# A change to a kernel

A Trainium2 kernel in raw Bass for eight cores. Each change is traced through the code before it is run; then its result is given, and at the end why.

## The inputs

From the reference program:

~~~python
kernel_name = 'mk_sandwich_d2_jaxref_r8_2bdd86'
~~~

The reference program's inputs, by name, type and shape, before any split over the cores:

~~~text
L0_attn_x: float32 [8, 512, 128]
L0_attn_Wq: float32 [128, 128]
L0_attn_gq: float32 [128]
L0_attn_bq: float32 [128]
L0_attn_Wk: float32 [128, 128]
L0_attn_gk: float32 [128]
L0_attn_bk: float32 [128]
L0_attn_Wv: float32 [128, 128]
L0_attn_gv: float32 [128]
L0_attn_bv: float32 [128]
L0_attn_Wp: float32 [128, 128]
L0_attn_bp: float32 [128]
L0_ffn_gate_w: float32 [16, 128]
L0_ffn_w1: float32 [16, 64, 128]
L0_ffn_w2: float32 [16, 128, 64]
L0_ffn_sfc1: float32 [256, 128]
L0_ffn_sfc2: float32 [256, 128]
L0_ffn_sfc3: float32 [128, 256]
L1_attn_W_Q: float32 [128, 128]
L1_attn_W_K: float32 [128, 128]
L1_attn_W_V: float32 [128, 128]
L1_attn_W_K_prime: float32 [128, 128]
L1_attn_W_O: float32 [128, 128]
L1_attn_alpha: float32 []
L1_ffn_wqkv: float32 [2, 128, 1536]
L1_ffn_q_scale: float32 [2, 64]
L1_ffn_k_scale: float32 [2, 64]
L1_ffn_wo: float32 [2, 512, 128]
L1_ffn_ln_g: float32 [2, 128]
L1_ffn_ln_b: float32 [2, 128]
L1_ffn_w1: float32 [2, 128, 682]
L1_ffn_b1: float32 [2, 682]
L1_ffn_w2: float32 [2, 341, 128]
L1_ffn_b2: float32 [2, 128]
~~~

## The kernel

This version passes the check below. Parts that the changes do not touch are left out, as marked.

~~~python
from contextlib import ExitStack
import numpy as np
import concourse.bass as bass
from concourse import mybir
ALU = mybir.AluOpType
ACT = mybir.ActivationFunctionType
AX = mybir.AxisListType
F32 = mybir.dt.float32
F32R = mybir.dt.float32r
BF16 = mybir.dt.bfloat16
U32 = mybir.dt.uint32
P = 128
B, N, D = 8, 512, 128
T = N // P
# ... lines 15 to 20 left out
EXPERTS, HID_E, SHARED = 16, 64, 256
UNITS = SHARED // P + EXPERTS * HID_E // P
HEADS, HD = 16, 8
G = HEADS // 4
LAYERS, LH, LD = 2, 8, 64
# ... lines 26 to 30 left out
def build(nc, x, wl0, gb, bp, gate, ew_a, ew_u, ew_d, wl1, alpha, wqkv, qks, wo, lngb, fw1, fb1, fw2, fb2,
          c_mat, c_sel, c_band, c_small, c_rot, c_place, out):
    ctx = ExitStack()
    with ctx:
# ... lines 35 to 38 left out
        ps = ctx.enter_context(nc.psum_tensor("ps", [P, 8, 512], F32))
        arena = ctx.enter_context(nc.sbuf_tensor("arena", [P, 8192], F32))
        arena2 = ctx.enter_context(nc.sbuf_tensor("arena2", [P, TILES * (D + 1)], F32))
# ... lines 42 to 50 left out
        bp_sb = sb("bp_sb", [P, D])
        gate_sb = sb("gate_sb", [P, EXPERTS])
        wa_sb = sb("wa_sb", [P, UNITS, P])
        wu_sb = sb("wu_sb", [P, 2, P])
        wd_sb = sb("wd_sb", [P, UNITS, D])
        w1_sb = sb("w1_sb", [P, 5, D])
# ... lines 57 to 68 left out
        ident, shift, carry, blocks = (mats[:, i, :] for i in range(4))
# ... lines 70 to 95 left out
        sig = part(2048, 3, N, arena=arena2)
        x_in = sb("x_in", [P, T, D])
        xa = sb("xa", [P, T, D])
        xb = sb("xb", [P, T, D])
        xc = xa
        o_rows = sb("o_rows", [P, T, D])
        xn = sb("xn", [P, T, D])
        xT = sb("xT", [P, N])
        hT = sb("hT", [P, N])
        y = x_in
        ln_st = sb("ln_st", [P, T, 6])
        ln_mv = sb("ln_mv", [P, T, 2])
        ln_ve = sb("ln_ve", [P, T])
        ln_rs = sb("ln_rs", [P, T])
# ... lines 110 to 123 left out
        act_h = sb("act_h", [P, 2, N])
        hid = sb("hid", [P, 2, N])
        cov = hid[:, 1, 0:D + 1]
        vv, vvw = hid[:, 0, 0:D], hid[:, 0, D:2 * D]
# ... lines 128 to 138 left out
        att = o_rows
# ... lines 140 to 151 left out
        rows_of = (y, o_rows, y)
# ... lines 153 to 164 left out
        s_w = {use: signal(f"s_w_{use}") for use in ("norm", "moe", "staged", "heads", "local")}
# ... lines 166 to 172 left out
        p_var = signal("p_var")
# ... lines 174 to 186 left out
        n_aff = signal("n_aff")
        s_var = signal("s_var")
        s_rstd = signal("s_rstd")
        s_rows = signal("s_rows")
        s_turned = signal("s_turned")
        s_cols = signal("s_cols")
        s_vone = signal("s_vone")
        a_var = signal("a_var")
        a_rstd = signal("a_rstd")
        a_rows = signal("a_rows")
# ... lines 197 to 204 left out
        s_oput = signal("s_oput")
# ... lines 206 to 212 left out
        s_silu = signal("s_silu")
        s_hid = signal("s_hid")
        s_down = signal("s_down")
# ... lines 216 to 225 left out
        s_amax = signal("s_amax")
# ... lines 227 to 235 left out
        s_lout = signal("s_lout")
        l_qkv = signal("l_qkv")
        l_sq = signal("l_sq")
# ... lines 239 to 271 left out
        LOADS = {
            "norm": [(gb_sb[:], gb), (bp_sb[:], bp)],
            "moe": [(gate_sb[:], gate), (sel_f, c_sel), (wa_sb[:], ew_a), (wu_sb[:], ew_u), (wd_sb[:], ew_d)],
            "staged": [(band_f, c_band), (rot_in, c_rot), (qks_sb[:], qks), (place_in, c_place),
                       (alpha_sb[:, 0:1], alpha)],
            "heads": [(w1_sb[:], wl1)],
# ... lines 278 to 281 left out
        LOADED = {use: 16 * len(loads) for use, loads in LOADS.items()}
# ... lines 283 to 291 left out
        KINDS = (1, 0, 2)
        TERMS = ((0, 0, 1), (0, 1, 0), (0, 1, 0))
# ... lines 294 to 302 left out
        HALF_AT = dict(turn_rows=(-20, -4), shift=(16, 43), turn_normed=(25, 51), up0=(26, 54), up1=(30, 56),
                       up2=(32, 57), down0=(36, 59), down1=(44, 63), down2=(45, 63),
                       copy_rows=(-21, 1), copy_normed=(27, 49), gelu0=(30, 57), gelu1=(39, 60), gelu2=(43, 62),
                       moments=(18, 36), normed=(20, 44), hid0=(26, 53), hid1=(28, 54), hid2=(35, 56),
                       bias=(34, 51), rows=(37, 62), last_moments=(52, 63), last_normed=(52, 66), last_added=(57, 79),
                       rstd=(18, 38), last_rstd=(61, 79))
# ... lines 309 to 330 left out
        def tiles_before(k):
            return T * (k - 1) if k <= 2 else 2 * T + 2 * (k - 3)
# ... lines 333 to 335 left out
        def _(sp):
            def store_out():
                for h in range(2):
                    half = slice(2 * h, 2 * h + 2)
                    sp.wait_ge(s_final, h + 1)
                    sp.dma_start(out_rows[:, half, :], xc[:, half, :]).then_inc(s_out, 16)
            sp.dma_start(x_in[:, :, :], x[:, 0:T, :]).then_inc(p_own, 16)
# ... lines 343 to 345 left out
            for use, loads in LOADS.items():
                for dst, src in loads:
                    sp.dma_start(dst, src).then_inc(s_w[use], 16)
            def spread(g, kind):
                dst = q_max[:, g, :] if kind == 0 else kk[:, g, kind - 1, :]
                for r in range(3):
                    src = (near, left)[TERMS[kind][r]]
                    sp.dma_start(dst[r:P:4, :].bitcast(F32), src[32 * g:32 * g + 32, kind, :].bitcast(F32))\
# ... lines 354 to 370 left out
        def _(pool):
# ... lines 372 to 375 left out
            pool.wait_ge(p_var, 1)
            pool.tensor_tensor(ln_rs[:, :], ln_ve[:, :], half_neg[:, 0:T], ALU.pow).then_inc(p_rstd, 1)
            for c in range(CHUNKS):
                r = slice(c * CHUNK, (c + 1) * CHUNK)
                pool.wait_ge(p_var, c + 2)
                pool.tensor_tensor(r_rs[:, r], r_ve[:, r], half_neg[:, 0:CHUNK], ALU.pow)
                pool.drain()
                pool.tensor_tensor(r_nm[:, r], r_mv[:, r, 0], r_rs[:, r], ALU.mult)
                pool.drain()
                pool.tensor_scalar(r_nm[:, r], r_nm[:, r], -1.0, None, ALU.mult).then_inc(p_rstd, 1)
            pool.wait_ge(n_var, 1)
# ... lines 387 to 392 stand in the diff
                pool.wait_ge(a_var, k)
                pool.tensor_tensor((ln_rs, ln_rs2)[k - 1][:, :], ln_ve[:, :], half_neg[:, 0:T], ALU.pow).then_inc(a_rstd, 1)
            pool.wait_ge(s_w["staged"], LOADED["staged"])
            pool.wait_ge(s_disp, 1)
            pool.memset(mx[:, :, :, :].bitcast(F32), 0.0)
            pool.tensor_copy(ident_r[:, :], ident)
            pool.tensor_copy(place[:, :, :], place_in[:, :, :])
            pool.memset(q_max[:, :, :].bitcast(F32), 0.0)
            for a in range(2):
                pool.tensor_copy(kk[:, :, a, :], k_ones[:, a:a + 1].unsqueeze(2).to_broadcast([P, G, N]))
            pool.drain()
# ... lines 404 to 406 left out
            pool.tensor_scalar(alpha_sb[:, 1:2], alpha_sb[:, 0:1], -1.0, 1.0, ALU.mult, ALU.add)
            pool.drain().then_inc(c_heads, 1)
            def rstd(k, m=T):
                dst = ln_rs2 if k in (2, 4) else ln_rs
                pool.wait_ge(s_var, k)
                pool.tensor_tensor(dst[:, 0:m], ln_ve[:, 0:m], half_neg[:, 0:m], ALU.pow).then_inc(s_rstd, 1)
            pool.tensor_tensor(v_aug[:, :, :, :].rearrange("p t h c -> p (t h) c"),
                               one_at_hd.unsqueeze(1).to_broadcast([P, T * HEADS, 32]),
                               zero.unsqueeze(2).to_broadcast([P, T * HEADS, 32]), ALU.add).then_inc(s_vone, 1)
            pool.memset(kT[:, :, 64:P], 0.0)
# ... lines 417 to 422 stand in the diff
                for i in range(2):
                    sc = qks_sb[:, l, i, :].unsqueeze(1).to_broadcast([P, T, LD])
                    pool.tensor_tensor(rot[:, l, 2 * i, :, :], rot_in[:, 2 * i, :, :], sc, ALU.mult)
                    for a in range(2):
                        pool.tensor_tensor(rot[:, l, 2 * i + 1, :, a * H:(a + 1) * H],
                                           rot_in[:, 2 * i + 1, :, a * H:(a + 1) * H],
                                           qks_sb[:, l, i, (1 - a) * H:(2 - a) * H].unsqueeze(1)
                                           .to_broadcast([P, T, H]), ALU.mult)
            pool.drain().then_inc(c_local, 1)
            for g in range(G - 1):
                pool.wait_ge(s_onrm, 2 * g + 2)
                first, second = (o_nrm[:, i, :, :].rearrange("p (t j) d -> p t (j d)", t=T) for i in range(2))
                pool.tensor_tensor(att[:, :, 32 * g:32 * g + 32], first, second, ALU.add).then_inc(s_att, 1)
            rstd(3)
            rstd(4)
# ... lines 438 to 441 left out
            def q_rows(l, t):
# ... lines 443 to 446 left out
                pool.tensor_tensor(qk_rows[:, 0, :], rq[:, 0, :], rq[:, 1, :], ALU.add).then_inc(l_qrow, 1)
            def norm_probs(l, t, e):
                pool.wait_ge(l_r, half_no(l, t, e))
                pool.tensor_tensor(l_p[:, e:LH:2, :], l_p[:, e:LH:2, :],
                                   l_rec[:, e:LH:2].unsqueeze(2).to_broadcast([P, PAIRS, P]), ALU.mult)\
                    .then_inc(l_pn, 1)
            for l, n in timetable():
# ... lines 454 to 468 left out
                h = half_at(n, "rstd")
                if h is not None:
                    rstd(half_norm_no(l, h), 2)
                h = half_at(n, "last_rstd")
                if h is not None and l == LAYERS - 1:
                    rstd(last_norm_no(h), 2)
        @block.scalar
        def _(act):
            act.dma_start(small[:], c_small).then_inc(s_small, 16)
            for dst, src in FIRST_LOADS:
                act.dma_start(dst, src).then_inc(s_w0, 16)
# ... lines 480 to 482 left out
            act.copy(xT[:, :], ps[:, 0, :]).then_inc(p_cols, 1)
# ... lines 484 to 491 left out
            act.wait_ge(n_aff, 1)
            for i in (2, 0, 1):
                act.activation(sig[:, i, :], ps[:, 1 + i, :], ACT.Sigmoid,
# ... lines 495 to 498 left out
            act.copy(vvw[:, :], ps[:, 4, P:2 * P]).then_inc(s_vvw, 1)
            def columns(k, dst):
                act.wait_ge(s_turned, k)
                act.copy(dst, ps[:, 0, :]).then_inc(s_cols, 1)
            act.wait_ge(a_turned, 2)
            act.copy(xT[:, :], ps[:, 0, :]).then_inc(a_cols, 1)
# ... lines 505 to 507 left out
            for n in range(UNITS):
# ... lines 509 to 512 left out
                if n >= 2:
                    act.wait_ge(s_hid, n - 1)
                act.activation(act_h[:, n % 2, :], ps[:, 1 + n % 2, :], ACT.Silu).then_inc(s_silu, 1)
            columns(1, xT[:, :])
# ... lines 517 to 538 left out
            def placed(i):
                act.wait_ge(s_placed, i + 1)
                dst = (kk[:, 0, 0, :], q_max[:, 0, :])[i]
                act.activation(dst, ps[:, (2, 6)[i], :], ACT.Identity, bias=(k_ones[:, 0:1], 0.0)[i]).then_inc(s_first, 1)
# ... lines 543 to 562 left out
            columns(2, xT[:, :])
            act.wait_ge(s_zero, 1)
            act.wait_ge(s_w["local"], LOADED["local"])
            def columns_late(l, h):
                act.wait_ge(s_turned, turn_no(l, 0, h))
# ... lines 568 to 571 left out
            def normed_columns(l, h):
                act.wait_ge(s_turned, turn_no(l, 1, h))
                act.activation(xT[:, H2 * h:H2 * h + H2], ps[:, sum_bank[h], 0:H2], ACT.Identity,
                               bias=lngb_sb[:, l, 1:2], scale=lngb_sb[:, l, 0:1]).then_inc(s_cols, 1)
            def gelu(l, h, c):
# ... lines 577 to 580 left out
                act.activation(act_h[0:m, i % 2, 0:H2], ps[0:m, up_bank[h] + c % 2, 0:H2], ACT.Gelu,
                               bias=fb1_sb[0:m, l, 1, c:c + 1]).then_inc(f_act, 1)
            def squares(l, t, c):
# ... lines 584 to 586 left out
                act.wait_ge(l_qkv, 3 * (i - 1) + (2, 1)[c])
                act.activation(sq[:, c, :], ps[:, c, :], ACT.Square).then_inc(l_sq, 1)
            def values(l, t):
                i = l * T + t + 1
                act.wait_ge(l_qkv, 3 * i)
# ... lines 592 to 653 left out
                if t is not None:
                    turned_probs(l, t, 1)
                h = half_at(n, "copy_normed")
                if h is not None:
                    normed_columns(l, h)
                for c in range(len(FF)):
                    h = half_at(n, f"gelu{c}")
                    if h is not None:
                        gelu(l, h, c)
                        if c == len(FF) - 1 and h == 1 and l + 1 < LAYERS:
                            act.activation(scratch[:, :], zero, ACT.Exp)
# ... lines 665 to 673 stand in the diff
                dve.drain()
                dve.tensor_scalar(ln_ve[:, :], ln_mv[:, :, 1], EPS, None, ALU.add).then_inc(var, 1)
            def normed(src, dst, rows=None):
                for t in range(T):
                    tile = dve.tensor_scalar(dst[:, t, :], src[:, t, :], ln_mv[:, t, 0:1], ln_rs2[:, t:t + 1],
                                             ALU.subtract, ALU.mult)
# ... lines 680 to 689 stand in the diff
                dve.drain()
                dve.wait_ge(rstd, k)
                dve.scalar_tensor_tensor(ln_ve[:, :], ln_rs[:, :], -EPS, ln_cov[:, :], ALU.mult, ALU.add)
                dve.drain()
                dve.tensor_tensor(ln_ve[:, :], ln_ve[:, :], ln_rs[:, :], ALU.mult)
# ... lines 695 to 701 stand in the diff
                dve.tensor_tensor(ln_mv[:, :, 0], ln_nm[:, :], x_mu[:, :], ALU.add)
                dve.drain()
                dve.wait_ge(rstd, k + 1)
                normed(shifted, dst, rows)
                for t in range(T):
                    dve.tensor_scalar(x_new[:, t, :], shifted[:, t, :], ln_nm[:, t:t + 1], None, ALU.subtract)
# ... lines 708 to 714 stand in the diff
            def rest_stats(c):
                r = slice(c * CHUNK, (c + 1) * CHUNK)
                dve.wait_ge(p_rest[c], 16)
                for t in range(c * CHUNK, (c + 1) * CHUNK):
                    dve.bn_stats(r_st[:, t, :], x_rest[:, t, :])
                dve.drain()
                for t in range(c * CHUNK, (c + 1) * CHUNK):
                    dve.bn_aggr(r_mv[:, t, :], r_st[:, t, :])
                dve.drain()
                dve.tensor_scalar(r_ve[:, r], r_mv[:, r, 1], EPS, None, ALU.add).then_inc(p_var, 1)
            dve.wait_ge(p_rstd, 1)
            for t in range(T):
                dve.tensor_scalar(xn_all[:, t, 0:D], x_in[:, t, :], ln_mv[:, t, 0:1], ln_rs[:, t:t + 1],
                                  ALU.subtract, ALU.mult).then_inc(p_rows, 1)
# ... lines 729 to 731 left out
            for t in range((CHUNKS - 1) * CHUNK, REST):
                dve.tensor_scalar(xn_all[:, T + t, 0:D], x_rest[:, t, :], r_rs[:, t:t + 1], r_nm[:, t:t + 1],
                                  ALU.mult, ALU.add).then_inc(p_last, 1)
            dve.wait_ge(s_w["norm"], LOADED["norm"])
            dve.tensor_scalar(bn[:, 4, :], gb_sb[:, 1:6:2], 4.0, -4.0, ALU.mult, ALU.add)
            dve.wait_ge(p_wcov, 1)
            dve.tensor_tensor(wcov[:, :, :], ps[:, 5, 0:3 * D].rearrange("p (i d) -> p i d", i=3), w0[:, 0:3, :],
                              ALU.mult).then_inc(p_prod, 1)
            dve.tensor_copy(h_mean[:, :], ps[:, 6, 0:3])
            dve.drain()
            dve.tensor_tensor(h_sq[:, :], h_mean[:, :], h_mean[:, :], ALU.mult)
            dve.drain()
            dve.wait_ge(p_diag, 1)
            dve.tensor_tensor(bn[:, 0, :], ps[:, 7, 0:3], h_sq[:, :], ALU.subtract)
            dve.drain()
            dve.tensor_scalar(bn[:, 0, :], bn[:, 0, :], 0.0, EPS, ALU.max, ALU.add).then_inc(n_var, 1)
            dve.wait_ge(n_rstd, 1)
            dve.scalar_tensor_tensor(bn[:, 2, :], bn[:, 1, :], 4.0, gb_sb[:, 0:6:2], ALU.mult, ALU.mult)
            dve.drain()
            dve.tensor_tensor(bn[:, 0, :], bn[:, 2, :], h_mean[:, :], ALU.mult)
            dve.drain()
            dve.tensor_tensor(bn[:, 3, :], bn[:, 4, :], bn[:, 0, :], ALU.subtract).then_inc(n_aff, 1)
            dve.wait_ge(s_vvps, 1)
# ... lines 755 to 765 stand in the diff
            dve.tensor_copy(logit[:, :, :], ps[:, 6, 0:T * EXPERTS].rearrange("p (t e) -> p t e", t=T))
            dve.drain()
            for t in range(T):
                dve.max(top_v[:, t, :], logit[:, t, :])
            dve.drain()
            dve.tensor_tensor(top_d[:, :], top_v[:, :, 1], top_v[:, :, 0], ALU.subtract).then_inc(s_top, 1)
            for t in range(T):
                dve.max_index(top_i[:, t, :], top_v[:, t, :], logit[:, t, :])
            dve.drain()
            dve.tensor_copy(top_if[:, :, :], top_i[:, :, 0:2])
            dve.drain()
            iota_b = iota.unsqueeze(1).to_broadcast([P, T, EXPERTS])
            for i in range(2):
                dve.tensor_tensor(disp[:, i, :, :], iota_b,
# ... lines 780 to 785 stand in the diff
            dve.drain()
            dve.tensor_tensor(disp[:, 0, :, :], disp[:, 2, :, :], disp[:, 3, :, :], ALU.add)
# ... lines 788 to 793 stand in the diff
            dve.tensor_copy(disp_p[:, :, E:2 * E], disp[:, 1, :, :])
# ... lines 795 to 808 stand in the diff
                    .then_inc(s_left, 1)
            def maxima(n):
                s, qt, j = n // 16, n // 4 % 4, n % 4
                if s >= 2 and n % 16 == 0:
                    dve.wait_ge(s_mps, s - 1)
                dve.wait_ge(s_aps, n + 1)
                c = 32 * j + 3 + 4 * (s % 2)
                dve.tensor_reduce(mx[:, s % 2, qt, c:c + 1], ps[:, 3 + n % 3, :], AX.X, ALU.max,
                                  negate=True).then_inc(s_amax, 1)
            def output(s):
                g, a = divmod(s, 2)
# ... lines 820 to 825 left out
                dve.scalar_tensor_tensor(o_nrm[:, a, :, :], o[:, :, 0:HD], alpha_sb[:, a:a + 1],
                                         rec[:, :].unsqueeze(2).to_broadcast([P, T * 4, HD]), ALU.mult, ALU.mult)\
                    .then_inc(s_onrm, 1)
                if a == 1 and g == G - 1:
                    dve.drain()
                    first, second = (o_nrm[:, i, :, :].rearrange("p (t j) d -> p t (j d)", t=T) for i in range(2))
                    dve.tensor_tensor(att[:, :, 32 * g:32 * g + 32], first, second, ALU.add)
            dve.wait_ge(c_heads, 1)
            remainder(KINDS[0])
            remainder(KINDS[1])
            for k in range(BODIES):
                s, r = k // STEP - 1, k % STEP
                if k == 1:
                    remainder(KINDS[2])
                if k < EXPS:
                    maxima(2 * k)
                    maxima(2 * k + 1)
                if r == 7 and s >= 1:
# ... lines 844 to 851 stand in the diff
                    dve.bn_stats(half_st[:, i, 0, :], rows_of[l][:, 2 * h + i, 0:64])
                    dve.bn_stats(half_st[:, i, 1, :], ps[:, up_bank[h], 64 * i:64 * i + 64])
                dve.drain()
                for i in range(2):
                    dve.bn_aggr(ln_mv[:, i, :], half_st[:, i, :, :].rearrange("p a s -> p (a s)"))
                dve.drain()
                dve.tensor_scalar(ln_ve[:, 0:2], ln_mv[:, 0:2, 1], EPS, None, ALU.add).then_inc(s_var, 1)
            def half_normed(l, h):
                dve.wait_ge(s_rstd, half_norm_no(l, h))
                for i in range(2):
                    for dst, src in ((xn[:, 2 * h + i, 0:64], rows_of[l][:, 2 * h + i, 0:64]),
                                     (xn[:, 2 * h + i, 64:P], ps[:, up_bank[h], 64 * i:64 * i + 64])):
                        last = dve.tensor_scalar(dst, src, ln_mv[:, i, 0:1], ln_rs[:, i:i + 1],
                                                 ALU.subtract, ALU.mult)
                    last.then_inc(s_rows, 1)
                dve.drain()
            def hidden(l, h, c):
# ... lines 869 to 872 left out
                dve.scalar_tensor_tensor(hid[0:m, i % 2, 0:H2], ps[0:m, up_bank[h] + c % 2, H2:N],
                                         fb1_sb[0:m, l, 0, c:c + 1], act_h[0:m, i % 2, 0:H2],
                                         ALU.add, ALU.mult).then_inc(f_hid, 1)
            def bias_added(l, h):
                src, dst = (v[:, 2 * h:2 * h + 2, :] for v in (rows_of[l], rows_of[l + 1]))
                dve.tensor_tensor(dst, src, fb2_sb[:, l, :].unsqueeze(1).to_broadcast([P, 2, D]), ALU.add)
            def ff_rows(l, h):
                dst = rows_of[l + 1][:, 2 * h:2 * h + 2, :]
                dve.drain()
                dve.wait_ge(f_down, chunk_no(l, h, 2) + 1)
                dve.tensor_tensor(dst, dst, ps[:, sum_bank[h], 0:H2].rearrange("p (t d) -> p t d", t=2), ALU.add)
                if l + 1 < LAYERS:
                    rows_ready(2)
                else:
                    dve.drain()
            def sums(l, t):
                i = l * T + t + 1
                dve.wait_ge(l_sq, 2 * i)
                if i >= 2:
                    dve.wait_ge(l_rnq, i - 1)
                dve.tensor_reduce(ssq[:, :, :], sq[:, :, :].rearrange("p i (h d) -> p i h d", d=LD), AX.X, ALU.add)
                dve.drain()
                dve.tensor_scalar(ssq[:, :, :], ssq[:, :, :], 1e-24, None, ALU.max).then_inc(l_ss, 1)
            def rotated(l, t, c):
                i = l * T + t + 1
                dve.wait_ge(l_sq, 2 * i - c)
                if i >= 2:
                    dve.wait_ge((l_qrow, l_krow)[c], i - 1)
                pa, pb = (rq[:, i, :].rearrange("p (h d) -> p h d", d=LD) for i in range(2)) if c == 0 else (ra, rb)
                src = ps[:, c, :].rearrange("p (h d) -> p h d", d=LD)
                cos = rot[:, l, 2 * c, t, :].unsqueeze(1).to_broadcast([P, LH, LD])
                dve.tensor_tensor(pa, src, cos, ALU.mult)
                for a in range(2):
                    sin = rot[:, l, 2 * c + 1, t, a * H:(a + 1) * H].unsqueeze(1).to_broadcast([P, LH, H])
                    last = dve.tensor_tensor(pb[:, :, a * H:(a + 1) * H], src[:, :, (1 - a) * H:(2 - a) * H], sin,
                                             ALU.mult)
                if c == 0:
                    last.then_inc(l_qprod, 1)
                else:
                    dve.drain()
                    dve.tensor_tensor(ra[:, :, :], ra[:, :, :], rb[:, :, :], ALU.add).then_inc(l_kread, 1)
            def scaled_k(l, t):
# ... lines 915 to 918 left out
                dve.tensor_tensor(qk_rows[:, 1, :].rearrange("p (h d) -> p h d", d=LD), ra[:, :, :],
                                  rn[:, t, 1, :].unsqueeze(2).to_broadcast([P, LH, LD]), ALU.mult)\
                    .then_inc(l_krow, 1)
            def local_scale(l, t):
                dve.wait_ge(l_rnq, l * T + t + 1)
                dve.tensor_scalar(l_sc[:, t % 2, :], rn[:, t, 0, :], 8.0, None, ALU.mult)
            def local_max(l, t, e):
# ... lines 926 to 930 left out
                dve.tensor_tensor(l_nb[:, r], l_mx[:, r], l_sc[:, t % 2, r], ALU.mult).then_inc(l_max, 1)
            def reciprocals(l, t, e):
                r = slice(e, LH, 2)
                dve.wait_ge(l_exp, half_no(l, t, e))
                dve.tensor_reduce(l_sum[:, r], l_p[:, r, :], AX.X, ALU.add)
                dve.drain()
                dve.reciprocal(l_rec[:, r], l_sum[:, r]).then_inc(l_r, 1)
            def last_moments(h):
                for i in range(2):
                    dve.bn_stats(ln_st[:, i, :], y[:, 2 * h + i, :])
                dve.drain()
                for i in range(2):
                    dve.bn_aggr(ln_mv[:, i, :], ln_st[:, i, :])
                dve.drain()
                dve.tensor_scalar(ln_ve[:, 0:2], ln_mv[:, 0:2, 1], EPS, None, ALU.add).then_inc(s_var, 1)
            def last_normed(h):
                dve.wait_ge(s_rstd, last_norm_no(h))
                for i in range(2):
                    dve.tensor_scalar(xn[:, 2 * h + i, :], y[:, 2 * h + i, :], ln_mv[:, i, 0:1],
                                      ln_rs[:, i:i + 1], ALU.subtract, ALU.mult)
                dve.drain()
            def last_added(h):
                half = slice(2 * h, 2 * h + 2)
                dve.tensor_tensor(xc[:, half, :], xc[:, half, :], xn[:, half, :], ALU.add).then_inc(s_final, 1)
            def output_added(l, t):
                dve.wait_ge(l_wo, l * T + t + 1)
                dve.tensor_tensor(rows_of[l][:, t, :], rows_of[l][:, t, :], ps[:, 7, 0:D], ALU.add)\
                    .then_inc(l_res, 1)
            dve.wait_ge(c_local, 1)
            dve.wait_ge(s_w["local"], LOADED["local"])
            for l, n in timetable():
                h = half_at(n, "moments")
# ... lines 963 to 999 left out
                for c in range(len(FF)):
                    h = half_at(n, f"hid{c}")
                    if h is not None:
                        hidden(l, h, c)
                h = half_at(n, "rows")
                if h is not None:
                    ff_rows(l, h)
                if l == LAYERS - 1:
                    h = half_at(n, "last_moments")
                    if h is not None:
                        last_moments(h)
                    h = half_at(n, "last_normed")
                    if h is not None:
                        last_normed(h)
                    h = half_at(n, "last_added")
                    if h is not None:
# ... lines 1016 to 1025 stand in the diff
                return last
            def stir(bank, times):
                for _ in range(times):
                    pe.matmul(ps[:, bank, :], calm[:, 0:P], calm[:, :], start=True, stop=True)
            pe.wait_ge(s_w0, FIRST_LOADED)
            pe.wait_ge(p_one, 1)
            def gram(i):
                last = pe.matmul(ps[:, 4, 0:D + 1], xn_all[:, i, 0:D], xn_all[:, i, :],
                                 start=(i == 0), stop=(i == TILES - 1))
                return last
            turn(xn_all[:, :, 0:D], ps[:, 0, :], p_rows).then_inc(p_turned, 1)
# ... lines 1037 to 1039 left out
            for i in range(3):
                pe.matmul(ps[:, 1 + i, :], w0[:, i, :], xT[:, :], start=True, stop=True).then_inc(p_h, 1)
# ... lines 1042 to 1048 left out
            stir(0, 1)
# ... lines 1050 to 1054 left out
            stir(0, 2)
            pe.wait_ge(p_prod, 1)
            for i in range(3):
                last = pe.matmul(ps[:, 7, i:i + 1], wcov[:, i, :], one, start=True, stop=True)
            last.then_inc(p_diag, 1)
            stir(0, 16)
            pe.wait_ge(s_sig, 1)
            for t in range(T):
                last = pe.transpose(ps[:, 3, t * P:(t + 1) * P], sig[:, 2, t * P:(t + 1) * P], ident)
            last.then_inc(a_turned, 1)
            stir(0, 3)
            pe.wait_ge(a_cols, 1)
# ... lines 1067 to 1084 stand in the diff
            pe.wait_ge(a_var, 2)
            stir(0, 5)
            turn(xn, ps[:, 0, :], a_rows).then_inc(a_turned, 1)
            stir(7, 2)
            pe.wait_ge(a_cols, 2)
            pe.wait_ge(s_w["moe"], LOADED["moe"])
            pe.wait_ge(c_moe, 1)
            for t in range(T):
                last = pe.matmul(ps[:, 6, t * EXPERTS:(t + 1) * EXPERTS], xT[:, t * P:(t + 1) * P], gate_sb[:, :],
                                 start=True, stop=True)
            last.then_inc(s_logit, 1)
# ... lines 1096 to 1104 stand in the diff
                    for t in range(T):
                        last = pe.matmul(ps[0:3 * EXPERTS, 5, t * P:(t + 1) * P], disp_p[:, t, :], ident_bf[:, :],
                                         start=True, stop=True)
                    last.then_inc(s_dispps, 1)
                if n >= 2:
                    pe.wait_ge(s_hid, n - 1)
                pe.matmul(ps[:, 1 + n % 2, :], wa_sb[:, n, :], xT[:, :], start=True, stop=True)
                if n < 2:
                    last = pe.matmul(ps[:, 3 + n % 2, :], wu_sb[:, n, :], xT[:, :], start=True, stop=True)
                else:
                    if n == 2:
# ... lines 1116 to 1120 left out
            down(UNITS - 1)
            stir(0, 8)
            pe.wait_ge(s_var, 1)
            stir(0, 10)
            pe.wait_ge(s_var, 2)
            stir(0, 5)
            turn_rows(1, xn)
            stir(5, 3)
            pe.wait_ge(s_cols, 1)
            pe.wait_ge(c_heads, 1)
            pe.wait_ge(s_w["heads"], LOADED["heads"])
            def project_heads(kind):
                pe.matmul(ps[:, KIND_BANK[kind], :], w1_sb[:, kind, :], xT[:, :], start=True, stop=True).then_inc(s_proj, 1)
            def scores_for_maxima(n):
# ... lines 1135 to 1144 left out
                if n >= 3:
                    pe.wait_ge(s_amax, n - 2)
                pe.matmul(ps[:, 3 + n % 3, :], q_max[r, g, qt * P:(qt + 1) * P], kk[r, g, a, :],
                          start=True, stop=True).then_inc(s_aps, 1)
            def turn_maxima(s):
                g, a = divmod(s, 2)
                stir(7, 2)
                pe.matmul(ps[:, 7, :], ident_r[:, :], q_max[:, g, :], start=True, stop=False, skip_group_check=True)
                pe.wait_ge(s_amax, 16 * (s + 1))
                for qt in range(T):
                    last = pe.matmul(ps[:, 7, qt * P:(qt + 1) * P], mx[:, a, qt, :], ident_r[:, :],
                                     start=False, stop=True, skip_group_check=True)
# ... lines 1157 to 1170 left out
            def weigh(w, h):
# ... lines 1172 to 1176 left out
                for j in range(4):
                    last = pe.matmul(ps[32 * j:32 * j + 32, 6, half], v_aug[:, kt, 4 * (s // 2) + j, :],
                                     prob[:, w % 3, j, half], start=(kt == 0 and h == 0), stop=(kt == T - 1),
                                     skip_group_check=True)
                last.then_inc(s_pv, 1)
            def turn_output(s):
                pe.wait_ge(s_oT, s + 1)
                for t in range(T):
                    last = pe.transpose(ps[:, 7, t * P:(t + 1) * P], oT[:, t * P:(t + 1) * P], ident)
                last.then_inc(s_ops, 1)
            def project_values():
                for t in range(T):
                    last = pe.matmul(ps[:, 7, t * P:(t + 1) * P], xT[:, t * P:(t + 1) * P], w1_sb[:, 3, :],
                                     start=True, stop=True)
                last.then_inc(s_vps, 1)
            def place_first(i):
                kind, bank = KINDS[i], (2, 6)[i]
                pe.wait_ge(s_near, i + 1)
                pe.matmul(ps[:, bank, :], place[:, 2 * i, :], near[:, kind, :], start=True, stop=False)
                pe.wait_ge(s_left, i + 1)
                pe.matmul(ps[:, bank, :], place[:, 2 * i + 1, :], left[:, kind, :], start=False, stop=True)\
# ... lines 1198 to 1200 left out
            stir(6, 1)
            place_first(0)
            stir(6, 2)
            place_first(1)
            stir(7, 3)
            free = (s_vaug, 1)
            for k in range(BODIES):
# ... lines 1208 to 1217 left out
                if e < 3:
                    stir(6, 3)
                if k > EXPS and e < EXPS:
                    stir(5, 2)
                if 3 <= e < EXPS + 3:
                    weigh((e - 3) // 2, (e - 3) % 2)
                if r == 0 and 0 <= s < STEPS:
                    pe.wait_ge(*free)
                    turn_maxima(s)
                    free = (s_shift, s + 1)
                if r == 7 and s >= 1:
# ... lines 1229 to 1242 stand in the diff
            pe.wait_ge(s_var, 4)
            stir(2, 5)
            def turn_half(l, what, h):
                k = turn_no(l, what, h)
                src = (rows_of[l], xn)[what]
                for i in range(2):
                    pe.wait_ge(s_rows, tiles_before(k) + i + 1)
                    o = H2 * (1 - what) + P * i
                    last = pe.transpose(ps[:, sum_bank[h], o:o + P], src[:, 2 * h + i, :], ident)
                last.then_inc(s_turned, 1)
            def project(l, t, c):
                i = l * T + t + 1
                if i >= 2:
                    pe.wait_ge((l_qprod, l_kread, l_v)[c], i - 1)
                pe.matmul(ps[:, c, :], hT[:, t * P:(t + 1) * P], wqkv_sb[:, l, c, :],
                          start=True, stop=True).then_inc(l_qkv, 1)
            def turn_q_or_k(l, t, c):
                i = l * T + t + 1
                rows, turned = ((l_qrow, l_qps), (l_krow, l_kps))[c]
                pe.wait_ge(rows, i)
                for a in range(PAIRS):
                    last = pe.transpose(ps[:, 6 - c, a * P:(a + 1) * P], qk_rows[:, c, a * P:(a + 1) * P], ident)
                last.then_inc(turned, 1)
            def local_masks(l, t):
                if l or t:
                    pe.wait_ge(l_exp, 2 * (l * T + t))
                if l and not t:
                    pe.wait_ge(f_hid, chunk_no(l - 1, 1, 2) + 1)
                masked = band[:, 0 if t else 1, :].unsqueeze(1).to_broadcast([P, PAIRS, P])
                for e in range(2):
                    pe.matmul(ps[:, 3 + e, :].rearrange("p (a c) -> p a c", a=PAIRS), ident_bf[:, :], masked,
                              start=True, stop=False, skip_group_check=True)
            def local_scores(l, t):
# ... lines 1276 to 1278 left out
                for a in range(PAIRS):
                    for w in range(2):
                        for e in range(2):
                            d, q = slice(64 * e, 64 * e + 64), slice(64 * w, 64 * w + 64)
                            last = pe.matmul(ps[q, 3 + e, a * P:(a + 1) * P].rearrange("p (b c) -> p b c", c=64),
                                             qT[d, t % 2, a, q], windows[d, a, 0:2, :] if w == 0 else windows[d, a, 0:4:3, :],
                                             start=False, stop=(a == PAIRS - 1), skip_group_check=True)
                            if a == PAIRS - 1 and w == 1:
                                last.then_inc(l_s, 1)
            def turn_probs(l, t, e):
                if t + 1 < T:
                    pe.wait_ge((l_kT, l_qT)[e], l * T + t + 2)
                if e == 0:
                    stir(5, 1)
                pe.wait_ge(l_pn, half_no(l, t, e))
                for a in range(PAIRS):
                    last = pe.transpose(ps[:, 5 + e, a * P:(a + 1) * P], l_p[:, 2 * a + e, :], ident)
                last.then_inc(l_pps, 1)
            def local_weigh(l, t):
# ... lines 1298 to 1301 left out
                for a in range(PAIRS):
                    for w in range(2):
                        for e in range(2):
                            h, q = 2 * a + e, slice(64 * w, 64 * w + 64)
                            last = pe.matmul(ps[64 * e:64 * e + 64, 7, a * P + 64 * w:a * P + 64 * w + 64],
                                             (v_mix, v_loc)[w][:, t, h * LD:(h + 1) * LD], l_pT[:, e, a, q],
                                             start=(a == 0 and w == 0), stop=(a == PAIRS - 1 and w == 1),
                                             skip_group_check=True)
# ... lines 1310 to 1327 left out
            def ff_up(l, h, c):
# ... lines 1329 to 1333 left out
                for a in range(2):
                    w = (1 - a) * HID_F + o
                    last = pe.matmul(ps[0:m, up_bank[h] + c % 2, H2 * a:H2 * a + H2], fw1_sb[:, l, w:w + m],
                                     xT[:, H2 * h:H2 * h + H2], start=True, stop=True)
                last.then_inc(f_up, 1)
            def ff_down(l, h, c):
                i, m = chunk_no(l, h, c), FF[c][1]
                pe.wait_ge(f_hid, i + 1)
                for t in range(2):
                    last = pe.matmul(ps[:, sum_bank[h], t * P:(t + 1) * P], hid[0:m, i % 2, t * P:(t + 1) * P],
                                     fw2_sb[0:m, l, c, :], start=(c == 0 and t == 0), stop=(c == 2),
                                     skip_group_check=True)
                last.then_inc(f_down, 1)
            pe.wait_ge(c_local, 1)
            pe.wait_ge(s_w["local"], LOADED["local"])
            turn_half(0, 0, 0)
            turn_half(0, 0, 1)
            for l, n in timetable():
# ... lines 1352 to 1361 left out
                if t is not None:
                    pe.wait_ge(s_cols, turn_no(l, 0, t // 2))
                    project(l, t, 1)
                    if l == 0 and n < AT["mask"]:
                        stir(4, 4)
# ... lines 1367 to 1394 left out
                if h is not None:
                    shift_upper(l, h)
                    if l == LAYERS - 1 and h == 1:
                        stir(5, 8)
                h = half_at(n, "turn_normed")
                if h is not None:
                    turn_half(l, 1, h)
                    if l == LAYERS - 1 and h == 1:
                        stir(5, 2)
# ... lines 1404 to 1454 left out
def kernel(**inputs):
# ... lines 1456 to 1461 left out
    def rows(v, shape):
# ... lines 1463 to 1467 left out
    arrays = {
        "wl0": np.stack([i[L0 + w].T for w in ("Wq", "Wk", "Wv", "Wp")], axis=1),
        "gb": np.stack([i[L0 + w] for w in ("gq", "bq", "gk", "bk", "gv", "bv")], axis=1),
        "bp": rows(i[L0 + "bp"], (P, D)),
        "gate": i[F0 + "gate_w"].T,
        "ew_a": cat([i[F0 + "sfc1"].T, i[F0 + "w1"].reshape(EXPERTS * HID_E, D).T]).reshape(D, UNITS, P),
        "ew_u": i[F0 + "sfc2"].T.reshape(D, 2, P),
        "ew_d": cat([i[F0 + "sfc3"].T, i[F0 + "w2"].transpose(0, 2, 1).reshape(EXPERTS * HID_E, D)], 0)
                .reshape(UNITS, P, D).transpose(1, 0, 2),
        "wl1": np.stack([i[L1 + w].T for w in ("W_Q", "W_K", "W_K_prime", "W_V", "W_O")], axis=1),
        "alpha": rows(i[L1 + "alpha"].reshape(1, 1), (P, 1)),
        "wqkv": i[F1 + "wqkv"].reshape(LAYERS, D, 3, INNER).transpose(1, 0, 2, 3),
        "qks": rows(np.stack([i[F1 + "q_scale"], i[F1 + "k_scale"]], axis=1)[None], (P, LAYERS, 2, LD)),
# ... lines 1481 to 1485 left out
        "fb2": rows(i[F1 + "b2"][None], (P, LAYERS, D)),
# ... lines 1487 to 1502 left out
~~~

## The check

Each version is built for the chip and then run in the instruction-level simulator with its race detector on. The run must end, and the outputs must be finite and agree with the reference within bounds. A version can fail by a data race, a semaphore race, a deadlock, NaN or inf, wrong values, a read of memory that it has not written, or a refusal by the build. The simulator fills memory that was never written with NaN and refuses most reads of bytes that still belong to an earlier tile.

## Change 1, to the kernel above

~~~diff
--- before.py
+++ after.py
@@ -387,6 +387,7 @@
             pool.tensor_tensor(bn[:, 1, :], bn[:, 0, :], half_neg[:, 0:3], ALU.pow).then_inc(n_rstd, 1)
             pool.wait_ge(s_w["moe"], LOADED["moe"])
             pool.wait_ge(s_w0, FIRST_LOADED)
+            pool.wait_ge(n_aff, 1)
             pool.tensor_copy(ident_bf[:, :], ident)
             pool.tensor_copy(sel[:, :, :], sel_f[:, :, :]).then_inc(c_moe, 1)
             for k in range(1, 3):
@@ -417,6 +418,7 @@
             pool.memset(v_mix[:, 0, :], 0.0)
             rstd(1)
             rstd(2)
+            pool.wait_ge(s_amax, 16)
             pool.tensor_copy(band[:, :, :], band_f[:, :, :])
             H = LD // 2
             for l in range(LAYERS):
@@ -665,9 +667,13 @@
         @block.vector
         def _(dve):
             H = LD // 2
-            def moments(src, var):
+            def in_banks(first, second):
+                return [ps[:, (first, second)[t // 2], t % 2 * P:(t % 2 + 1) * P] for t in range(T)]
+            def moments(src, var, ready=None, count=0):
                 for t in range(T):
-                    dve.bn_stats(ln_st[:, t, :], src[:, t, :])
+                    if ready is not None and t % 2 == 0:
+                        dve.wait_ge(ready, count + t // 2 + 1)
+                    dve.bn_stats(ln_st[:, t, :], src[t])
                 dve.drain()
                 for t in range(T):
                     dve.bn_aggr(ln_mv[:, t, :], ln_st[:, t, :])
@@ -680,10 +686,10 @@
                     if rows:
                         tile.then_inc(rows, 1)
                 dve.drain()
-            def residual_norm(k, src, x_old, shifted, x_new, dst, var, rstd, rows):
-                moments(src, var)
+            def residual_norm(k, src, ready, count, x_old, shifted, x_new, dst, var, rstd, rows):
+                moments(src, var, ready, count)
                 for t in range(T):
-                    dve.scalar_tensor_tensor(shifted[:, t, :], src[:, t, :], ln_mv[:, t, 0:1], x_old[:, t, :],
+                    dve.scalar_tensor_tensor(shifted[:, t, :], src[t], ln_mv[:, t, 0:1], x_old[:, t, :],
                                              ALU.subtract, ALU.mult, accum_out=ln_cov[:, t:t + 1])
                 dve.drain()
                 dve.tensor_scalar(ln_cov[:, :], ln_cov[:, :], 2.0 / D, None, ALU.mult)
@@ -695,7 +701,7 @@
                 dve.drain()
                 dve.tensor_tensor(ln_ve[:, :], ln_ve[:, :], x_vk[:, :], ALU.add).then_inc(var, 1)
                 for t in range(T):
-                    dve.scalar_tensor_tensor(shifted[:, t, :], src[:, t, :], ln_rs[:, t:t + 1], x_old[:, t, :],
+                    dve.scalar_tensor_tensor(shifted[:, t, :], src[t], ln_rs[:, t:t + 1], x_old[:, t, :],
                                              ALU.mult, ALU.add)
                 dve.tensor_tensor(ln_nm[:, :], ln_mv[:, :, 0], ln_rs[:, :], ALU.mult)
                 dve.drain()
@@ -708,7 +714,7 @@
                 dve.tensor_scalar(x_vk[:, :], ln_ve[:, :], 1.0, None, ALU.add)
                 dve.drain()
             dve.wait_ge(p_own, 16)
-            moments(x_in, p_var)
+            moments([x_in[:, t, :] for t in range(T)], p_var)
             dve.drain()
             dve.tensor_scalar(x_vk[:, :], ln_ve[:, :], 1.0, None, ALU.add)
             dve.tensor_copy(x_mu[:, :], ln_mv[:, :, 0])
@@ -755,11 +761,7 @@
             dve.tensor_tensor(vv[:, :], ps[:, 4, 0:P], blocks, ALU.mult).then_inc(s_vv, 1)
             dve.wait_ge(s_sig, 3)
             dve.tensor_tensor(sig[:, 0, :], sig[:, 0, :], sig[:, 1, :], ALU.mult).then_inc(s_qk, 1)
-            dve.wait_ge(s_oput, 1)
-            dve.tensor_tensor(xb[:, :, :], ps[:, 3, :].rearrange("p (t d) -> p t d", t=T),
-                              bp_sb[:, :].unsqueeze(1).to_broadcast([P, T, D]), ALU.add)
-            dve.drain()
-            residual_norm(1, xb, x_in, o_rows, xa, xn, a_var, a_rstd, a_rows)
+            residual_norm(1, in_banks(3, 5), s_oput, 0, x_in, o_rows, xa, xn, a_var, a_rstd, a_rows)
             def rows_ready(tiles):
                 dve.drain().then_inc(s_rows, tiles)
             dve.wait_ge(s_logit, 1)
@@ -780,6 +782,12 @@
                                   top_if[:, :, i].unsqueeze(2).to_broadcast([P, T, EXPERTS]), ALU.is_equal)
             dve.drain()
             dve.wait_ge(s_topw, 1)
+            def unit(n):
+                dve.wait_ge(s_silu, n + 1)
+                if n >= 2:
+                    dve.wait_ge(s_down, n - 1)
+                dve.tensor_tensor(hid[:, n % 2, :], ps[:, 3 + n % 2, :], act_h[:, n % 2, :], ALU.mult)\
+                    .then_inc(s_hid, 1)
             for i in range(2):
                 dve.tensor_tensor(disp[:, 2 + i, :, :], disp[:, i, :, :],
                                   top_w[:, i, :].unsqueeze(2).to_broadcast([P, T, EXPERTS]), ALU.mult)
@@ -788,6 +796,7 @@
             dve.drain()
             E = EXPERTS
             dve.tensor_copy(disp_p[:, :, 0:E], disp[:, 0, :, :])
+            unit(0)
             dve.drain()
             dve.tensor_tensor(disp[:, 1, :, :], disp[:, 0, :, :], disp_p[:, :, 0:E], ALU.subtract)
             dve.drain()
@@ -795,14 +804,9 @@
             dve.drain()
             dve.tensor_tensor(disp_p[:, :, 2 * E:3 * E], disp[:, 1, :, :], disp_p[:, :, E:2 * E], ALU.subtract)\
                 .then_inc(s_disp, 1)
-            for n in range(UNITS):
-                dve.wait_ge(s_silu, n + 1)
-                if n >= 2:
-                    dve.wait_ge(s_down, n - 1)
-                dve.tensor_tensor(hid[:, n % 2, :], ps[:, 3 + n % 2, :], act_h[:, n % 2, :], ALU.mult)\
-                    .then_inc(s_hid, 1)
-            dve.wait_ge(s_down, UNITS)
-            residual_norm(1, ps[:, 7, :].rearrange("p (t d) -> p t d", t=T), xa, o_rows, xb, xn, s_var, s_rstd, s_rows)
+            for n in range(1, UNITS):
+                unit(n)
+            residual_norm(1, in_banks(7, 6), s_down, UNITS - 1, xa, o_rows, xb, xn, s_var, s_rstd, s_rows)
             def remainder(kind):
                 dve.wait_ge(s_near, KINDS.index(kind) + 1)
                 dve.tensor_tensor(left[:, kind, :], ps[:, KIND_BANK[kind], :], near[:, kind, :].bitcast(F32), ALU.subtract)\
@@ -844,8 +848,7 @@
                     output(s - 1)
             dve.wait_ge(s_att, G - 1)
             rows_ready(T)
-            dve.wait_ge(s_lout, 1)
-            residual_norm(3, ps[:, 1, :].rearrange("p (t d) -> p t d", t=T), xb, o_rows, xc, y, s_var, s_rstd, s_rows)
+            residual_norm(3, in_banks(1, 3), s_lout, 0, xb, o_rows, xc, y, s_var, s_rstd, s_rows)
             def half_moments(l, h):
                 dve.wait_ge(l_shps, 2 * l + h + 1)
                 for i in range(2):
@@ -1016,10 +1019,8 @@
                         last_added(h)
         @block.tensor
         def _(pe):
-            def turn(src, dst, rows=None, count=0, idle=None):
+            def turn(src, dst, rows=None, count=0):
                 for t in range(T):
-                    if idle is not None:
-                        stir(idle, 1)
                     if rows:
                         pe.wait_ge(rows, count + (t + 1))
                     last = pe.transpose(dst[:, t * P:(t + 1) * P], src[:, t, :], ident)
@@ -1067,18 +1068,22 @@
             for t in range(T):
                 last = pe.matmul(ps[:, 4, 0:P], v_rows[:, t, :], v_rows[:, t, :], start=(t == 0), stop=(t == T - 1))
             last.then_inc(s_vvps, 1)
-            stir(0, 1)
+            pe.wait_ge(s_w["norm"], LOADED["norm"])
+            for bank in (3, 5):
+                pe.matmul(ps[:, bank, 0:2 * P], ident, bp_sb[:, :].unsqueeze(1).to_broadcast([P, 2, D]),
+                          start=True, stop=False, skip_group_check=True)
             pe.wait_ge(s_vv, 1)
             pe.matmul(ps[:, 4, P:2 * P], vv[:, :], w0[:, 3, :], start=True, stop=True).then_inc(s_vvwps, 1)
             stir(0, 1)
             pe.wait_ge(s_vvw, 1)
             pe.wait_ge(s_qk, 1)
             for t in range(T):
-                last = pe.matmul(ps[:, 3, t * P:(t + 1) * P], sig[:, 0, t * P:(t + 1) * P], vvw[:, :],
-                                 start=True, stop=True)
-            last.then_inc(s_oput, 1)
+                last = pe.matmul(ps[:, (3, 5)[t // 2], t % 2 * P:(t % 2 + 1) * P], sig[:, 0, t * P:(t + 1) * P],
+                                 vvw[:, :], start=False, stop=True, skip_group_check=True)
+                if t % 2 == 1:
+                    last.then_inc(s_oput, 1)
             def turn_rows(k, src):
-                turn(src, ps[:, 0, :], s_rows, tiles_before(k), idle=5).then_inc(s_turned, 1)
+                turn(src, ps[:, 0, :], s_rows, tiles_before(k)).then_inc(s_turned, 1)
             stir(0, 10)
             pe.wait_ge(a_var, 1)
             stir(0, 10)
@@ -1096,9 +1101,11 @@
             def down(n):
                 pe.wait_ge(s_hid, n + 1)
                 for t in range(T):
-                    last = pe.matmul(ps[:, 7, t * P:(t + 1) * P], hid[:, n % 2, t * P:(t + 1) * P], wd_sb[:, n, :],
-                                     start=(n == 0 and t == 0), stop=(n == UNITS - 1), skip_group_check=True)
-                last.then_inc(s_down, 1)
+                    last = pe.matmul(ps[:, (7, 6)[t // 2], t % 2 * P:(t % 2 + 1) * P],
+                                     hid[:, n % 2, t * P:(t + 1) * P], wd_sb[:, n, :],
+                                     start=(n == 0 and t % 2 == 0), stop=(n == UNITS - 1), skip_group_check=True)
+                    if t == T - 1 or n == UNITS - 1 and t % 2 == 1:
+                        last.then_inc(s_down, 1)
             for n in range(UNITS):
                 if n == 2:
                     pe.wait_ge(s_disp, 1)
@@ -1229,14 +1236,15 @@
                     pe.wait_ge(*free)
                     turn_output(s - 1)
                     free = (s_onrm, s)
-            stir(2, 8)
+            stir(2, 5)
             turn_rows(2, att)
             stir(2, 2)
             pe.wait_ge(s_cols, 2)
             for t in range(T):
-                last = pe.matmul(ps[:, 1, t * P:(t + 1) * P], xT[:, t * P:(t + 1) * P], w1_sb[:, 4, :],
-                                 start=True, stop=True)
-            last.then_inc(s_lout, 1)
+                last = pe.matmul(ps[:, (1, 3)[t // 2], t % 2 * P:(t % 2 + 1) * P], xT[:, t * P:(t + 1) * P],
+                                 w1_sb[:, 4, :], start=True, stop=True)
+                if t % 2 == 1:
+                    last.then_inc(s_lout, 1)
             stir(2, 6)
             pe.wait_ge(s_var, 3)
             stir(2, 10)
~~~

### Trace

1. The diff, hunk by hunk.
- Pool waits `n_aff` ≥ 1 before writing `ident_bf` and `sel`.
- Pool waits `s_amax` ≥ 16 before writing `band`.
- `in_banks` builds four [P,128] views over two banks. `moments` takes a list and two optional waits.
- `residual_norm` gains `ready, count` and reads `src[t]`, in both places.
- The `x_in` call becomes a list.
- The first residual reads banks 3 and 5. The bias add into `xb` and its drain go.
- `unit(n)` is defined earlier, `unit(0)` moves between two `disp_p` steps, and the MoE residual reads banks 7 and 6.
- The third residual reads banks 1 and 3.
- `turn` loses `idle`. PE preloads the bias in banks 3 and 5, and the o-projection accumulates with `start=False`.
- `down` splits over banks 7 and 6 with an additional `s_down` increment. The `s_lout` projection splits over banks 1 and 3. `stir(2, 8)` becomes 5.

2. Can Pool's `n_aff` wait close a cycle? DVE increments `n_aff` after `dve.wait_ge(n_rstd, 1)`, and Pool's `n_rstd` increment is two waits earlier on its own queue. The printed DVE inputs on that stretch are `p_rstd`, the norm loads, `p_wcov` and `p_diag`; Pool has already issued its `p_rstd` work. No cycle.

3. Can `s_amax` ≥ 16 hold for ever? DVE enters its heads loop after `c_heads`, which Pool issues earlier, and Pool's `rstd(1)`, `rstd(2)` and `s_vone` also precede the new wait. `maxima(2k)` and `maxima(2k+1)` for k=0..7 give 16 increments. In those trips n//16 is 0, so there is no `s_mps` wait, and `output` needs s ≥ 1. What Pool delays is `band`, `rot` and `c_local`. DVE's and PE's `c_local` waits come after their heads loops. Pool's first `s_att` addition waits on `s_onrm` ≥ 2, which is later than maximum 16. The wait ends.

4. Are banks 3 and 5 free at the bias preload? Bank 3 held `ps[:, 1 + i, :]` for i=2, read by the sigmoid; PE then waited `s_sig` ≥ 1 and transposed `sig[:, 2]` into bank 3. Before reading `v_rows` PE waits `a_cols` ≥ 1. The copy itself is in left-out lines, but `v_rows` is the evacuated bank and that wait precedes its use. Bank 5 held the `wcov` operand; DVE's read increments `p_prod`, which PE awaited. The other sigmoids read banks 1 and 2, and DVE's `vv` reads bank 4, so no other engine shares bank 3 or 5.

5. Is the preload operand ready and legal? `bp_sb` is written by a "norm" load, and PE now waits `LOADED["norm"]` = 32, the full count of two DMAs. `ident` came with `FIRST_LOADED`, awaited at the head of PE. The moving operand is `[P, 2, D]` with a zero step, 256 columns; the output is `ps[:, bank, 0:2 * P]`, 256 fp32 columns, half a bank. The open question is shape: the output is two-dimensional against a three-dimensional moving operand, whereas `local_masks` rearranges its output to match `masked`. The element counts agree and the access patterns are legal for the engine; the Trainium skill does not say that ranks must match. A builder refusal cannot be excluded from the printed lines, and none is shown.

6. Does the bias survive and get added? The PSUM page of the Trainium skill says that `first_mm` clears bits over the whole bank and that later writes without it add where the bit is set. Each bank receives one start matmul over columns 0:256, then t=0,1 (bank 3) or t=2,3 (bank 5) at columns 0:128 and 128:256 with `start=False`. Between them PE writes bank 4 (`vvw`) and bank 0 (`stir`). Identity times the broadcast row gives `bp` in every row, because `bp_sb` holds the bias repeated over partitions. The sum equals the removed addition.

7. First residual: `s_oput` reaches 1 after t=1 and 2 after t=3. `moments` waits 0+0+1=1 at t=0 and 2 at t=2. While DVE reads bank 3, PE writes bank 5: different banks. The two `scalar_tensor_tensor` calls read one PSUM input plus SBUF `x_in`. Removing the `xb` write leaves `xb` first written as `x_new` of the second residual, and first read as `x_old` of the third.

8. When is bank 3 rewritten? The up matmul n=0 writes `ps[:, 3 + n % 2, :]` after PE's `a_cols` ≥ 2, which follows the turn on `a_rows`. `a_rows` comes from `normed(shifted, ...)`, after the second `src` read and several drains. Bank 5 is rewritten by the dispatch matmuls after `s_disp`, later still. Both rewrites are ordered.

9. `unit(0)`: it waits `s_silu` ≥ 1. PE computes n=0 and n=1 without `s_disp`, which it awaits only at n == 2; ACT's first Silu has a printed `s_hid` wait only for n ≥ 2. `s_topw` was met beforehand. ACT lines around the loop head are left out. `unit(0)` writes `hid[:, 0]`, shared with `vv` and `vvw`, whose PE readers ended before `s_oput`=2. The `disp_p` copy is still followed by a drain before its use. The later units run n=1..9, as UNITS = 2+8 = 10, so none is doubled.

10. `down`: n=0 starts bank 7 at t=0 and bank 6 at t=2; t=1 and t=3 find cleared bits and overwrite, and later n accumulate. Bank 6 held the logits; DVE copied them before `s_top`, and `down(0)` waits `s_hid` ≥ 1, later on DVE. The other printed MoE writes use banks 1 to 5.

11. `s_down`: n=0..8 add 1 each, giving 9. At n=9, t=1 makes 10 and t=3 makes 11. `unit(n)` still waits n-1, for example 8 for n=9, met by downs 0..7. The residual's count is 9, so waits are 10 and 11. At 10 bank 7 is complete; PE is on bank 6. Every increment is PE's and in order. After that PE's work is in bank 0, and banks 5, 6, 7 only beyond `s_rows`, which follows the last source read.

12. Third residual: banks 1 and 3. Bank 3's last maximum precedes DVE's `rows_ready(T)`, which `turn_rows(2, att)` awaits, and `output` needs the finished probabilities, so the earlier readers are done. `s_lout` reaches 1, then 2, matching `count`=0. `o_rows` is `att`; it is overwritten only after both waits, past PE's transposes. PE's stirs use bank 2. `turn_half` waits `s_rows`, so `local_masks` into bank 3 comes after the reads.

13. The removed `idle` stirs produced no consumed data, and the printed `turn` calls pass no `idle`. The shorter `stir` changes time only.

14. Weighing: the counts, banks and accumulation bits all agree. The riskiest new access is the bias preload with accumulation on it; bank 5's release is closed by `pe.wait_ge(p_prod, 1)`, bank 3's by `a_cols`, the operand by `LOADED["norm"]`. The residual doubt is the rank of that matmul's output and the left-out waits. The forecast is a pass.

Verdict before the run: it passes the check (chance of passing: 81 in 100).

### Result

The version passed the check. It also gave the right result on a Trainium2 chip.

## Why change 1 passed

A near version failed with a data race:

~~~text
PsumBankConflict: PSUM bank conflict (core 0): DVE READ(ps) and the earlier PE WRITE(ps) both use PSUM bank 3, partitions 0-31, and nothing orders them: the earlier instruction is PE instruction #84 and engine DVE is only synchronized with PE instructions through #81.
Prior Instruction I-2280 :  PE Matmult out=[dt.float32@ps_set+1920:[[4096, 128], [1, 128]]] in=[dt.float32@hid_set+128:[[1024, 128], [1, 128]], dt.float32@arena2_set+2432:[[4128, 128], [1, 128]]] start_tensor_calc=False stop_tensor_calc=True tile_size=(128, 128) tile_position=(0, 0)  update:S[s_oput]++1
[cut]
~~~

From that version to this one (the hunks that bear on the fault; 9 others are left out):

~~~diff
--- before.py
+++ after.py
@@ -668,9 +668,11 @@
         def _(dve):
             H = LD // 2
+            def in_banks(first, second):
+                return [ps[:, (first, second)[t // 2], t % 2 * P:(t % 2 + 1) * P] for t in range(T)]
             def moments(src, var, ready=None, count=0):
                 for t in range(T):
-                    if ready is not None:
-                        dve.wait_ge(ready, count + t + 1)
-                    dve.bn_stats(ln_st[:, t, :], src[:, t, :])
+                    if ready is not None and t % 2 == 0:
+                        dve.wait_ge(ready, count + t // 2 + 1)
+                    dve.bn_stats(ln_st[:, t, :], src[t])
                 dve.drain()
                 for t in range(T):
@@ -760,5 +762,5 @@
             dve.wait_ge(s_sig, 3)
             dve.tensor_tensor(sig[:, 0, :], sig[:, 0, :], sig[:, 1, :], ALU.mult).then_inc(s_qk, 1)
-            residual_norm(1, ps[:, 3, :].rearrange("p (t d) -> p t d", t=T), s_oput, 0, x_in, o_rows, xa, xn, a_var, a_rstd, a_rows)
+            residual_norm(1, in_banks(3, 5), s_oput, 0, x_in, o_rows, xa, xn, a_var, a_rstd, a_rows)
             def rows_ready(tiles):
                 dve.drain().then_inc(s_rows, tiles)
@@ -1067,16 +1069,18 @@
                 last = pe.matmul(ps[:, 4, 0:P], v_rows[:, t, :], v_rows[:, t, :], start=(t == 0), stop=(t == T - 1))
             last.then_inc(s_vvps, 1)
-            stir(0, 1)
+            pe.wait_ge(s_w["norm"], LOADED["norm"])
+            for bank in (3, 5):
+                pe.matmul(ps[:, bank, 0:2 * P], ident, bp_sb[:, :].unsqueeze(1).to_broadcast([P, 2, D]),
+                          start=True, stop=False, skip_group_check=True)
             pe.wait_ge(s_vv, 1)
             pe.matmul(ps[:, 4, P:2 * P], vv[:, :], w0[:, 3, :], start=True, stop=True).then_inc(s_vvwps, 1)
             stir(0, 1)
-            pe.wait_ge(s_w["norm"], LOADED["norm"])
-            pe.matmul(ps[:, 3, :], ident, bp_sb[:, :].unsqueeze(1).to_broadcast([P, T, D]),
-                      start=True, stop=False, skip_group_check=True)
             pe.wait_ge(s_vvw, 1)
             pe.wait_ge(s_qk, 1)
             for t in range(T):
-                pe.matmul(ps[:, 3, t * P:(t + 1) * P], sig[:, 0, t * P:(t + 1) * P], vvw[:, :],
-                          start=False, stop=True, skip_group_check=True).then_inc(s_oput, 1)
+                last = pe.matmul(ps[:, (3, 5)[t // 2], t % 2 * P:(t % 2 + 1) * P], sig[:, 0, t * P:(t + 1) * P],
+                                 vvw[:, :], start=False, stop=True, skip_group_check=True)
+                if t % 2 == 1:
+                    last.then_inc(s_oput, 1)
             def turn_rows(k, src):
                 turn(src, ps[:, 0, :], s_rows, tiles_before(k)).then_inc(s_turned, 1)
~~~

The riskiest place is the first residual, where DVE starts on the o-projection while PE is still writing it. `in_banks(3, 5)` and `last.then_inc(s_oput, 1)` under `if t % 2 == 1` keep it right. At `s_oput` ≥ 1 tiles 0 and 1, the only ones in bank 3, are complete and PE has moved to bank 5. `moments` waits for 2 before it reads bank 5.

The near version put all four tiles in bank 3, incremented `s_oput` after each and waited `count + t + 1`. The message names a PE write at `ps_set+1920`. That is 3*512 + 384, so tile 3 of bank 3, and it is PE instruction #84. DVE is synchronized through #81, which is tile 0. The read is therefore likely the `bn_stats` of tile 0, made after the wait for 1, which leaves the three later writes to the bank unordered against it.

The columns are disjoint, and that does not help. The deciding rule is stated by the message and by the Trainium skill's PSUM page: two engines on one bank and quadrant collide whatever the address. The same page says a collision on the chip raises an error and readers mostly get wrong data; the near version was not run there.

The bias preload has the same split: one start matmul per bank, then `start=False` additions.

The trace in hindsight. The forecast was right. Step 7 decided it: `s_oput` 1 releases bank 3 and 2 releases bank 5, so DVE and PE are on different banks, which is exactly what the near version lacked. The result settles the doubt of step 5: the builder took a two-dimensional output of 256 columns with a `[P, 2, D]` moving operand. Step 4 inferred the evacuation of bank 3 into `v_rows` from left-out lines, and step 9 relied on an Act loop head that is partly left out. Step 12 took the release of bank 3 partly from the unprinted start of `output`. The closing step ranked the preload above the per-bank handover of step 7; both were closed.

To carry over. When a consumer is let in before a whole PSUM result is finished, check that every semaphore step that it waits for completes the bank it then reads and that the producer's remaining writes go to another bank or quadrant; disjoint columns of one bank and quadrant are not enough.
